# A change to a kernel

A Trainium2 kernel in Tile for eight cores. Each change is traced through the code before it is run; then its result is given, and at the end why.

## The inputs

From the reference program:

~~~python
kernel_name = 'mk_macaron_d1_jaxref_r4_acb5e0'
_drawn_inputs = setup_float32
def setup_float32(seed: int=0):
    np.random.seed(seed)
    _w = jnp.asarray
    def _L0_attn_setup():
        import jax, jax.numpy as jnp
        import numpy as np
        B, S, D, H = (2, 512, 256, 16)
        DK = D // H
        NEG = -65504.0
        key = jax.random.key(0)
        ks = jax.random.split(key, 5)
        scale = 1.0 / np.sqrt(D)
        return {'x': jax.random.normal(ks[0], (B, S, D), dtype=jnp.float32), 'W_q': jax.random.normal(ks[1], (D, D), dtype=jnp.float32) * scale, 'W_k': jax.random.normal(ks[2], (D, D), dtype=jnp.float32) * scale, 'W_v': jax.random.normal(ks[3], (D, D), dtype=jnp.float32) * scale, 'W_o': jax.random.normal(ks[4], (D, D), dtype=jnp.float32) * scale}
    _L0_attn_in = _L0_attn_setup()
    def _L0_ffn_setup():
        import jax, jax.numpy as jnp
        import numpy as np
        B, S, D = (4, 1024, 256)
        H = 1024
        RH = 256
        E = 16
        K = 2
        NS = 1
        def _swiglu(x, w1, w2, w3):
            return jax.nn.silu(x @ w1) * (x @ w2) @ w3
        key = jax.random.key(0)
        ks = jax.random.split(key, 9)
        s = 0.02
        return {'x': jax.random.normal(ks[0], (B, S, D), dtype=jnp.float32), 'router_w': jax.random.normal(ks[1], (D, E), dtype=jnp.float32) * s, 'expert_bias': jnp.zeros((E,), dtype=jnp.float32), 'shared_w1': jax.random.normal(ks[2], (NS, D, H), dtype=jnp.float32) * s, 'shared_w2': jax.random.normal(ks[3], (NS, D, H), dtype=jnp.float32) * s, 'shared_w3': jax.random.normal(ks[4], (NS, H, D), dtype=jnp.float32) * s, 'routed_w1': jax.random.normal(ks[5], (E, D, RH), dtype=jnp.float32) * s, 'routed_w2': jax.random.normal(ks[6], (E, D, RH), dtype=jnp.float32) * s, 'routed_w3': jax.random.normal(ks[7], (E, RH, D), dtype=jnp.float32) * s}
    _L0_ffn_in = _L0_ffn_setup()
    _d = {'L0_attn_x': _L0_attn_in['x'], 'L0_attn_W_q': _L0_attn_in['W_q'], 'L0_attn_W_k': _L0_attn_in['W_k'], 'L0_attn_W_v': _L0_attn_in['W_v'], 'L0_attn_W_o': _L0_attn_in['W_o'], 'L0_ffn_router_w': _L0_ffn_in['router_w'], 'L0_ffn_expert_bias': _L0_ffn_in['expert_bias'], 'L0_ffn_shared_w1': _L0_ffn_in['shared_w1'], 'L0_ffn_shared_w2': _L0_ffn_in['shared_w2'], 'L0_ffn_shared_w3': _L0_ffn_in['shared_w3'], 'L0_ffn_routed_w1': _L0_ffn_in['routed_w1'], 'L0_ffn_routed_w2': _L0_ffn_in['routed_w2'], 'L0_ffn_routed_w3': _L0_ffn_in['routed_w3']}
    _x0 = _d['L0_attn_x']
    _d['L0_attn_x'] = jax.random.normal(jax.random.fold_in(jax.random.key(0), 1), (8, 512, 256), dtype=_x0.dtype)
    del _x0
    return _d
def setup_float32(seed=0):
    import zlib
    import numpy as np
    out = dict(_drawn_inputs(seed))
    spreads = {'L0_ffn_expert_bias': (0.0, 0.54)}
    factors = {'L0_ffn_router_w': 5.86,
     'L0_ffn_routed_w1': 4.339,
     'L0_ffn_routed_w2': 4.295,
     'L0_ffn_routed_w3': 4.292}
    for name, (base, spread) in spreads.items():
        noise = np.random.default_rng([zlib.crc32(name.encode()), seed]).standard_normal(out[name].shape)
        drawn = base * np.exp(spread * noise) if base else spread * noise
        out[name] = jnp.asarray(drawn.astype(out[name].dtype))
    for name, factor in factors.items():
        out[name] = (out[name] * factor).astype(out[name].dtype)
    return out
def setup_inputs():
    return {k: jnp.asarray(v).astype(jnp.bfloat16) for k, v in setup_float32(0).items()}
~~~

## The kernel

This version passes the check below.

~~~python
import numpy as np
import concourse.bass as bass
import concourse.tile as tile
from concourse import mybir
F32 = mybir.dt.float32
BF = mybir.dt.bfloat16
FH = mybir.dt.float16
I32 = mybir.dt.int32
U32 = mybir.dt.uint32
ACT = mybir.ActivationFunctionType
ALU = mybir.AluOpType
AX = mybir.AxisListType
PSUM = bass.MemoryType.PSUM
def input_shard_spec():
    return {"L0_attn_x": (("core_a", "core_b", "hbm"), None, None)}
class K:
    pass
def layernorm(k, x):
    nc = k.nc
    st = k.small.tile([128, 4, 6], F32, name="bnst")
    mv = k.small.tile([128, 4, 2], F32, name="bnmv")
    for t in range(4):
        nc.vector.bn_stats(st[:, t], x[:, t])
        nc.vector.bn_aggr(mv[:, t], st[:, t])
    rstd = k.small.tile([128, 4], F32, name="rstd")
    nc.vector.tensor_scalar(rstd[:], mv[:, :, 1], 1e-5, None, op0=ALU.add)
    nc.gpsimd.tensor_tensor(rstd[:], rstd[:], k.mhalf[:, 0:4], op=ALU.pow)
    xn = k.work.tile([128, 4, 256], F32, name="xn")
    for t in range(4):
        nc.vector.tensor_scalar(xn[:, t], x[:, t], mv[:, t, 0:1], rstd[:, t : t + 1], op0=ALU.subtract, op1=ALU.mult)
    return xn, mv
def transpose_x(k, xn, low):
    nc = k.nc
    xT = k.work.tile([128, 2, 512], FH, name="xT")
    xL = k.work.tile([128, 2, 512], FH, name="xL") if low else None
    for d in range(2):
        ps = k.ps_m.tile([128, 512], F32, name="tp", tag="m")
        for t in range(4):
            nc.tensor.transpose(ps[:, t * 128 : (t + 1) * 128], xn[:, t, d * 128 : (d + 1) * 128], k.id32[:])
        nc.scalar.activation(xT[:, d], ps[:], ACT.Copy)
        if low:
            nc.vector.tensor_tensor(xL[:, d], ps[:], xT[:, d], op=ALU.subtract)
    return xT, xL
LIGHT = 64
NWIDE = 6
def ffn(k, x, ins, last=False, hook=None):
    nc, tc = k.nc, k.tc
    xn, mv = layernorm(k, x)
    warm = k.small.tile([1, 1], F32, name="warm")
    nc.scalar.activation(warm[:], mv[0:1, 0, 1:2], ACT.Silu)
    xT, xL = transpose_x(k, xn, True)
    xh = k.work.tile([128, 4, 256], FH, name="xh")
    nc.gpsimd.tensor_copy(xh[:], xn[:])
    y = k.ps_y.tile([128, 4, 256], F32, name="y")
    def up_half(w1, w2, g, pool=False, h=None):
        h1 = k.ps_h.tile([128, 512], F32, name="h1")
        h3 = k.ps_h.tile([128, 512], F32, name="h3")
        for d in range(2):
            nc.tensor.matmul(h1[:], w1(d), xT[:, d], start=(d == 0), stop=(d == 1))
        for d in range(2):
            nc.tensor.matmul(h3[:], w2(d), xT[:, d], start=(d == 0), stop=(d == 1))
        s = k.hs.tile([128, 512], FH, name="s")
        nc.scalar.activation(s[:], h1[:], ACT.Silu)
        if g is not None:
            s2 = k.hs.tile([128, 512], FH, name="s2")
            nc.vector.tensor_tensor(s2[:], s[:], g, op=ALU.mult)
            s = s2
        if h is None:
            h = k.hs.tile([128, 512], FH, name="h")
        if pool:
            u = k.hs.tile([128, 512], FH, name="u")
            nc.scalar.activation(u[:], h3[:], ACT.Copy)
            nc.gpsimd.tensor_tensor(h[:], u[:], s[:], op=ALU.mult)
        else:
            nc.vector.tensor_tensor(h[:], h3[:], s[:], op=ALU.mult)
        return h
    def down_half(h, w3, first=False, final=False):
        for t in range(4):
            nc.tensor.matmul(y[:, t], h[:, t * 128 : (t + 1) * 128], w3, start=(first and t % 2 == 0), stop=final,
                             skip_group_check=True)
    def shared_up(j, **kw):
        return up_half(lambda d: k.sw1[:, d, j * 128 : (j + 1) * 128], lambda d: k.sw2[:, d, j * 128 : (j + 1) * 128], None, **kw)
    def shared(j, first=False, pool=False):
        down_half(shared_up(j, pool=pool), k.sw3[:, j], first=first)
    lg = k.ps_m.tile([128, 4, 16], F32, name="lg", tag="m")
    for t in range(4):
        for i, (src, d) in enumerate(((xT, 0), (xT, 1), (xL, 0), (xL, 1))):
            nc.tensor.matmul(lg[:, t], src[:, d, t * 128 : (t + 1) * 128], k.rwb[:, d], start=(i == 0), stop=(i == 3))
    th = k.small.tile([128, 4, 16], F32, name="th")
    nc.scalar.activation(th[:], lg[:], ACT.Tanh, scale=0.5)
    sel = k.small.tile([128, 4, 16], F32, name="sel")
    nc.vector.scalar_tensor_tensor(sel[:], th[:], 0.5, k.bias[:], op0=ALU.mult, op1=ALU.add)
    m8 = k.small.tile([128, 4, 8], F32, name="m8")
    i8 = k.small.tile([128, 4, 8], U32, name="i8")
    for t in range(4):
        nc.vector.max_with_indices(m8[:, t], i8[:, t], sel[:, t])
    oh = k.small.tile([128, 2, 4, 16], FH, name="oh")
    nc.vector.tensor_tensor(oh[:], k.iota16[:].unsqueeze(1).unsqueeze(1).to_broadcast([128, 2, 4, 16]),
                            i8[:, :, 0:2].rearrange("p t c -> p c t").unsqueeze(3).to_broadcast([128, 2, 4, 16]), op=ALU.is_equal)
    ohs = k.small.tile([128, 4, 16], FH, name="ohs")
    nc.vector.tensor_tensor(ohs[:], oh[:, 0], oh[:, 1], op=ALU.add)
    cps = k.ps_m.tile([16, 32], F32, name="cps", tag="m")
    for t in range(4):
        nc.tensor.matmul(cps[:, 0:16], k.onesh[:, 0:16], ohs[:, t], start=(t == 0), stop=(t == 3))
    for t in range(4):
        nc.tensor.matmul(cps[:, 16:17], ohs[:, t], k.onesh[:, 0:1], start=(t == 0), stop=(t == 3))
    cnt = cps[:, 0:17]
    key = k.small.tile([16, 17], F32, name="key")
    nc.vector.tensor_scalar(key[:], cnt, LIGHT + 0.5, 64.0, op0=ALU.is_gt, op1=ALU.mult)
    nc.vector.scalar_tensor_tensor(key[:], key[:], -32.0, cnt, op0=ALU.add, op1=ALU.mult)
    nc.vector.tensor_tensor(key[:], key[:], k.iota17[:], op=ALU.subtract)
    gt = k.small.tile([16, 16], F32, name="gt")
    nc.vector.tensor_scalar(gt[:], key[:, 0:16], key[:, 16:17], None, op0=ALU.is_gt)
    slot = k.small.tile([16, 1], F32, name="slot")
    nc.vector.tensor_reduce(slot[:], gt[:], axis=AX.X, op=ALU.add)
    perm = k.small.tile([16, 16], FH, name="perm")
    nc.vector.tensor_scalar(perm[:], k.iota16[0:16, :], slot[:], None, op0=ALU.is_equal)
    ewl = k.small.tile([16, 3], FH, name="ewl")
    lt = k.small.tile([16, 1], F32, name="lt")
    nc.vector.tensor_scalar(lt[:], cnt[:, 16:17], LIGHT + 0.5, None, op0=ALU.is_lt)
    nc.vector.tensor_scalar(ewl[:, 0:1], cnt[:, 16:17], LIGHT + 0.5, None, op0=ALU.is_gt)
    nc.vector.scalar_tensor_tensor(ewl[:, 1:2], cnt[:, 16:17], 0.5, lt[:], op0=ALU.is_gt, op1=ALU.mult)
    eps_ = k.ps_m.tile([1, 32], F32, name="eps", tag="m")
    nc.tensor.matmul(eps_[:, 0:16], k.pidxh[0:16, :], perm[:], start=True, stop=True)
    nc.tensor.matmul(eps_[:, 16:18], k.onesh[0:16, 0:1], ewl[:, 0:2], start=True, stop=True)
    eid = k.small.tile([1, 32], I32, name="eid")
    nc.vector.tensor_copy(eid[:, 0:18], eps_[:, 0:18])
    rr = k.small.tile([1, 2], F32, name="rr")
    more = k.small.tile([1, 1], F32, name="more")
    nc.vector.tensor_scalar(more[:], eps_[:, 17:18], 8.5, None, op0=ALU.is_gt)
    nc.vector.tensor_scalar(rr[:, 0:1], eps_[:, 17:18], -1.0, 16.0, op0=ALU.mult, op1=ALU.add)
    nc.vector.tensor_scalar(rr[:, 0:1], rr[:, 0:1], 2.0, -float(NWIDE), op0=ALU.max, op1=ALU.add)
    nc.vector.tensor_scalar(rr[:, 1:2], eps_[:, 16:17], -1.0, 8.0, op0=ALU.mult, op1=ALU.add)
    nc.vector.tensor_scalar(rr[:], rr[:], more[:], None, op0=ALU.mult)
    nc.vector.tensor_scalar(eid[:, 18:19], rr[:, 0:1], float(NWIDE), None, op0=ALU.add)
    nc.vector.tensor_tensor(eid[:, 19:20], rr[:, 1:2], eps_[:, 16:17], op=ALU.add)
    nc.vector.tensor_tensor(eid[:, 20:21], eid[:, 18:19], eid[:, 19:20], op=ALU.is_lt)
    ew = {}
    for grp in ((12, 13, 14, 15), (0,), (8, 9, 10, 11), (1,), (2,), (3,), (4,), (5,)):
        rs = {}
        for names in (("routed_w1", "routed_w2"), ("routed_w3",)):
            for i in grp:
                if i not in rs:
                    rs[i] = nc.sync.value_load(eid[0:1, i : i + 1], min_val=0, max_val=15)
                for nm in names:
                    w = k.ew.tile([128, 2, 256], BF, name=f"e{nm}{i}")
                    nc.sync.dma_start(out=w[:], in_=ins["L0_ffn_" + nm][bass.ds(rs[i], 1)].rearrange("e (k p) h -> p (e k) h", p=128))
                    ew.setdefault(i, []).append(w)
    sg = k.small.tile([128, 4, 16], F32, name="sg")
    nc.gpsimd.tensor_scalar(sg[:], th[:], 0.5, 0.5, op0=ALU.mult, op1=ALU.add)
    gate = k.small.tile([128, 4, 16], FH, name="gate")
    nc.vector.tensor_tensor(gate[:], ohs[:], sg[:], op=ALU.mult)
    rk = k.ps_m.tile([128, 4, 16], F32, name="rk", tag="m")
    for t in range(4):
        for u in range(t):
            nc.tensor.matmul(rk[:, t], k.ones128[:], ohs[:, u], start=(u == 0), stop=False)
        nc.tensor.matmul(rk[:, t], k.tri[:], ohs[:, t], start=(t == 0), stop=True)
    rank = k.small.tile([128, 4, 16], FH, name="rank")
    nc.vector.tensor_tensor(rank[:], rk[:], ohs[:], op=ALU.mult)
    gT = k.work.tile([16, 512], FH, name="gT")
    rT = k.work.tile([16, 512], FH, name="rT")
    gps = k.ps_m.tile([16, 2, 512], FH, name="gps", tag="m")
    for c, src in enumerate((gate, rank)):
        for t in range(4):
            nc.tensor.transpose(gps[:, c, t * 128 : (t + 1) * 128], src[:, t], k.idh[:])
    nc.scalar.activation(gT[:], gps[:, 0], ACT.Copy)
    nc.vector.tensor_copy(rT[:], gps[:, 1])
    perml = k.small.tile([16, 16], FH, name="perml")
    nc.vector.tensor_scalar(perml[:], perm[:], lt[:], None, op0=ALU.mult)
    sps = k.ps_m.tile([128, 2, 4, 16], F32, name="sps", tag="m")
    for t in range(4):
        nc.tensor.matmul(sps[:, 0, t], rT[:, t * 128 : (t + 1) * 128], perm[:], start=True, stop=True)
        nc.tensor.matmul(sps[:, 1, t], gT[:, t * 128 : (t + 1) * 128], perml[:], start=True, stop=True)
    srt = k.small.tile([128, 2, 4, 16], FH, name="srt")
    nc.vector.tensor_copy(srt[:], sps[:])
    def expert(i):
        dense(ew[i], perm[:, i : i + 1])
    def dense(ws, pc):
        w1, w2, w3 = ws
        gp = k.ps_m.tile([128, 512], F32, name="gp", tag="m")
        nc.tensor.matmul(gp[:], pc.to_broadcast([16, 128]), gT[:], start=True, stop=True)
        g = k.hs.tile([128, 512], FH, name="g")
        nc.scalar.activation(g[:], gp[:], ACT.Copy)
        for j in range(2):
            h = up_half(lambda d: w1[:, d, j * 128 : (j + 1) * 128], lambda d: w2[:, d, j * 128 : (j + 1) * 128], g[:])
            down_half(h, w3[:, j])
    def lights(lo, n):
        st = {}
        L = LIGHT
        def pick():
            st["P"] = P = k.lt.tile([128, 4, 4, L], FH, name="P")
            st["G"] = G = k.lt.tile([128, 4, 4, L], FH, name="G")
            sh = [128, 4, n, L]
            nc.vector.tensor_tensor(P[:, :, 0:n], srt[:, 0, :, lo : lo + n].unsqueeze(3).to_broadcast(sh),
                                    k.iotaL[:].unsqueeze(1).unsqueeze(1).to_broadcast(sh), op=ALU.is_equal)
            nc.gpsimd.tensor_tensor(G[:, :, 0:n], P[:, :, 0:n], srt[:, 1, :, lo : lo + n].unsqueeze(3).to_broadcast(sh), op=ALU.mult)
        def gather():
            xg = k.ps_m.tile([128, 2, 4 * L], F32, name="xg", tag="m")
            for d in range(2):
                for t in range(4):
                    nc.tensor.matmul(xg[:, d, 0 : n * L], xh[:, t, d * 128 : (d + 1) * 128],
                                     st["P"][:, t, 0:n].rearrange("p e s -> p (e s)"), start=(t == 0), stop=(t == 3))
            st["xg"] = xs = k.lt.tile([128, 2, 4, L], FH, name="xs")
            nc.vector.tensor_copy(xs[:, :, 0:n].rearrange("p d e s -> p d (e s)"), xg[:, :, 0 : n * L])
        def flip():
            gt_ = k.ps_m.tile([128, 2, 512], FH, name="gt_", tag="m")
            for pr in range(n // 2):
                for t in range(4):
                    nc.tensor.transpose(gt_[:, pr, t * 128 : (t + 1) * 128],
                                        st["G"][:, t, pr * 2 : pr * 2 + 2].rearrange("p e s -> p (e s)"), k.idh[:])
            st["GT"] = GT = k.lt.tile([128, 2, 512], FH, name="GT")
            nc.scalar.activation(GT[:, 0 : n // 2], gt_[:, 0 : n // 2], ACT.Copy)
        def up():
            xs = st["xg"]
            h1 = k.ps_h.tile([128, 2, 4, L], F32, name="h1")
            h3 = k.ps_h.tile([128, 2, 4, L], F32, name="h3")
            for wi, h in ((0, h1), (1, h3)):
                for j in range(2):
                    for e in range(n):
                        for d in range(2):
                            nc.tensor.matmul(h[:, j, e], ew[lo + e][wi][:, d, j * 128 : (j + 1) * 128], xs[:, d, e],
                                             start=(d == 0), stop=(d == 1))
            s = k.hs.tile([128, 2, 4, L], FH, name="s")
            nc.scalar.activation(s[:, :, 0:n], h1[:, :, 0:n], ACT.Silu)
            st["h"] = h = k.hs.tile([128, 2, 4, L], FH, name="h")
            nc.vector.tensor_tensor(h[:, :, 0:n], h3[:, :, 0:n], s[:, :, 0:n], op=ALU.mult)
        def down():
            yy = k.ps_m.tile([128, 2, 256], F32, name="yy", tag="m")
            for pr in range(n // 2):
                for j in range(2):
                    for e in range(2):
                        nc.tensor.matmul(yy[e * L : (e + 1) * L, pr], st["h"][:, j, pr * 2 + e], ew[lo + pr * 2 + e][2][:, j],
                                         start=(j == 0), stop=(j == 1), skip_group_check=True)
            st["ys"] = ys = k.lt.tile([128, 2, 256], FH, name="ys")
            nc.vector.tensor_copy(ys[:, 0 : n // 2], yy[:, 0 : n // 2])
        def combine():
            for pr in range(n // 2):
                for t in range(4):
                    nc.tensor.matmul(y[:, t], st["GT"][:, pr, t * 128 : (t + 1) * 128], st["ys"][:, pr], start=False, stop=False,
                                     skip_group_check=True)
        return [pick, gather, flip, up, down, combine]
    for j in range(4):
        shared(j, first=(j == 0), pool=True)
    nwide = nc.values_load(eid[0:1, 16:17], min_val=0, max_val=16)
    rare = nc.values_load(eid[0:1, 20:21], min_val=0, max_val=1)
    la = lights(12, 4)
    lb = lights(8, 4)
    pick, gather, flip, up, down, combine = range(6)
    la[pick]()
    la[gather]()
    lb[pick]()
    lb[gather]()
    shared(4)
    la[flip]()
    lb[flip]()
    shared(5)
    la[up]()
    shared(6)
    la[down]()
    expert(0)
    la[combine]()
    lb[up]()
    if hook:
        hook()
    lb[down]()
    expert(1)
    lb[combine]()
    h7 = k.work.tile([128, 512], FH, name="h7")
    shared_up(7, h=h7)
    def wide(i):
        if i < NWIDE:
            with tc.If(nwide > i):
                expert(i)
                wide(i + 1)
    wide(2)
    with tc.If(rare > 0):
        lo = nc.values_load(eid[0:1, 18:19], min_val=2, max_val=15)
        hi = nc.values_load(eid[0:1, 19:20], min_val=0, max_val=15)
        with tc.For_i(lo, hi) as i:
            r = nc.sync.value_load(eid[0:1, bass.ds(i, 1)], min_val=0, max_val=15)
            ws = []
            for nm in ("routed_w1", "routed_w2", "routed_w3"):
                w = k.rare.tile([128, 2, 256], BF, name="r" + nm)
                nc.sync.dma_start(out=w[:], in_=ins["L0_ffn_" + nm][bass.ds(r, 1)].rearrange("e (k p) h -> p (e k) h", p=128))
                ws.append(w)
            pc = k.rare.tile([16, 1], FH, name="pc")
            nc.vector.tensor_copy(pc[:], perm[:, bass.ds(i, 1)])
            dense(ws, pc[:])
    down_half(h7, k.sw3[:, 7], final=True)
    if last:
        xo = k.work.tile([128, 4, 256], BF, name="xo")
    else:
        xo = k.res.tile([128, 4, 256], F32, name="xr")
    for t in range(4):
        nc.vector.scalar_tensor_tensor(xo[:, t], y[:, t], 0.5, x[:, t], op0=ALU.mult, op1=ALU.add)
    return xo
def attention(k, x):
    nc, tc = k.nc, k.tc
    xn, mv = layernorm(k, x)
    warm = k.small.tile([1, 1], F32, name="warm")
    nc.scalar.activation(warm[:], mv[0:1, 0, 0:1], ACT.Exp, scale=0.0)
    xT, _ = transpose_x(k, xn, False)
    qT = k.att.tile([128, 4, 512], FH, name="qT")
    kT = k.att.tile([128, 4, 512], FH, name="kT")
    qsq = k.att.tile([128, 4, 512], BF, name="qsq")
    ksq = k.att.tile([128, 4, 512], BF, name="ksq")
    def proj(g):
        for dst, w in ((qT, k.wq), (kT, k.wk)):
            ps = k.ps_m.tile([128, 512], F32, name="qk", tag="m")
            for d in range(2):
                nc.tensor.matmul(ps[:], w[:, d, g].rearrange("p j c -> p (j c)"), xT[:, d], start=(d == 0), stop=(d == 1))
            if dst is kT:
                nc.vector.tensor_scalar(dst[:, g], ps[:], k.c16[:], None, op0=ALU.add)
            elif g == 0:
                nc.scalar.activation(dst[:, g], ps[:], ACT.Copy)
            else:
                nc.vector.tensor_copy(dst[:, g], ps[:])
        nc.gpsimd.tensor_tensor(qsq[:, g], qT[:, g], qT[:, g], op=ALU.mult)
        nc.vector.tensor_tensor(ksq[:, g], kT[:, g], kT[:, g], op=ALU.mult)
    def units(b):
        u = []
        for gi in range(2):
            u.append([(jj, 0, gi, 0) for jj in range(2)])
            u.append([(jj, c0, gi, kt) for c0, kt in ((0, 1), (384, 3)) for jj in range(2)])
        u.append([(jj, gi * 256, gi, 2) for gi in range(2) for jj in range(2)])
        return u
    def diag(p, i):
        if i in (0, 2):
            return p[:, :, 0:128]
        if i in (1, 3):
            return p[:].rearrange("p j (s c) -> p j s c", s=4)[:, :, 0:4:3, :]
        return p[:].rearrange("p j (s c) -> p j s c", s=2)[:, :, :, 0:128]
    def scores(b, items, p):
        sp = k.ps_s.tile([128, 2, 512], F32, name="sp")
        for jj, c0, gi, kt in items:
            q0, g, j = kt * 128, b // 2 * 2 + gi, b % 2 * 2 + jj
            nc.tensor.matmul(sp[:, jj, c0 : c0 + 512 - q0], kT[32 * j : 32 * j + 32, g, q0 : q0 + 128],
                             qT[32 * j : 32 * j + 32, g, q0:], start=True, stop=True)
        nc.scalar.activation(p[:], sp[:], ACT.Exp, scale=0.25)
    v = k.v
    proj(0)
    first = [k.att.tile([128, 2, 512], BF, name=f"p{i}") for i in range(5)]
    for i, it in enumerate(units(0)):
        if i < 3:
            proj(i + 1)
        scores(0, it, first[i])
    nps = k.ps_m.tile([128, 2, 64], F32, name="nps", tag="m")
    for c, sq in enumerate((qsq, ksq)):
        for g in range(4):
            for t in range(4):
                i = g * 4 + t
                nc.tensor.matmul(nps[:, c, i * 4 : i * 4 + 4], sq[:, g, t * 128 : (t + 1) * 128], k.blk4[:], start=True, stop=True)
    nmx = k.small.tile([128, 2], F32, name="nmx")
    nc.vector.tensor_reduce(nmx[:], nps[:], axis=AX.X, op=ALU.max)
    nrow = k.ps_m.tile([1, 2, 128], F32, name="nrow", tag="m")
    for c in range(2):
        nc.tensor.matmul(nrow[:, c], nmx[:, c : c + 1], k.id32[:], start=True, stop=True)
    n2 = k.small.tile([1, 2], F32, name="n2")
    nc.vector.tensor_reduce(n2[:], nrow[:], axis=AX.X, op=ALU.max)
    nf = k.small.tile([1, 1], F32, name="nf")
    nc.vector.tensor_tensor(nf[:], n2[:, 0:1], n2[:, 1:2], op=ALU.mult)
    ni = k.small.tile([1, 1], I32, name="ni")
    nc.vector.tensor_scalar(ni[:], nf[:], 57600.0, None, op0=ALU.is_le)
    for t in range(4):
        ps = k.ps_m.tile([128, 256], F32, name="vp", tag="m")
        for d in range(2):
            nc.tensor.matmul(ps[:], xT[:, d, t * 128 : (t + 1) * 128], k.wv[:, d], start=(d == 0), stop=(d == 1))
        nc.vector.tensor_copy(v[:, t, :, 0:16], ps[:].rearrange("p (h c) -> p h c", h=16))
    safe = nc.values_load(ni[0:1, 0:1], min_val=0, max_val=1)
    with tc.If(safe == 0):
        mexp = k.att.tile([128, 4, 4, 4, 32], BF, name="mexp")
        nc.gpsimd.memset(mexp[:], 0.0)
        for t in range(4):
            n = (t + 1) * 128
            for g in range(4):
                for jp in range(2):
                    sp = k.ps_s.tile([128, 2, 512], F32, name="sp")
                    for jj in range(2):
                        nc.tensor.matmul(sp[:, jj, t * 128 : n], k.idb[:], k.cmask[:], start=True, stop=False)
                    for jj in range(2):
                        j = jp * 2 + jj
                        nc.tensor.matmul(sp[:, jj, t * 128 : n], qT[32 * j : 32 * j + 32, g, t * 128 : n],
                                         kT[32 * j : 32 * j + 32, g, t * 128 : n], start=False, stop=True)
                        if t:
                            nc.tensor.matmul(sp[:, jj, : t * 128], qT[32 * j : 32 * j + 32, g, t * 128 : n],
                                             kT[32 * j : 32 * j + 32, g, : t * 128], start=True, stop=True)
                    nc.vector.tensor_reduce(mexp[:, t, g, jp * 2 : jp * 2 + 2, 16], sp[:, :, :n], axis=AX.X, op=ALU.max, negate=True)
        for g in range(4):
            ps = k.ps_m.tile([128, 512], F32, name="mT", tag="m")
            for t in range(4):
                nc.tensor.matmul(ps[:, t * 128 : (t + 1) * 128], mexp[:, t, g].rearrange("p j c -> p (j c)"), k.idb[:], start=True, stop=True)
            nc.vector.tensor_tensor(qT[:, g], ps[:], qT[:, g], op=ALU.add)
        for i, it in enumerate(units(0)):
            scores(0, it, first[i])
    osb = k.att.tile([128, 4, 256], FH, name="osb")
    oT = k.att.tile([128, 2, 512], FH, name="oT")
    for b in range(4):
        o = k.ps_y.tile([128, 4, 2, 2, 17], F32, name="o")
        nc.tensor.matmul(o[:].rearrange("p t i j c -> p (t i j c)"), k.zero[:, 0:128], k.zero[:], start=True, stop=False, skip_group_check=True)
        for i, it in enumerate(units(b)):
            if b == 0:
                p = first[i]
            else:
                p = k.pp.tile([128, 2, 512], BF, name="p")
                scores(b, it, p)
            m = diag(p, i)
            sh = list(m.shape)
            tri = k.tri[:].unsqueeze(1)
            if len(sh) == 4:
                tri = tri.unsqueeze(1)
            nc.vector.tensor_tensor(m, m, tri.to_broadcast(sh), op=ALU.mult)
            for jj, c0, gi, kt in it:
                h = (b // 2 * 2 + gi) * 4 + b % 2 * 2 + jj
                for t in range(kt, 4):
                    c = c0 + (t - kt) * 128
                    nc.tensor.matmul(o[:, t, gi, jj], p[:, jj, c : c + 128], v[:, kt, h, 0:17], start=False, stop=(i == 4),
                                     skip_group_check=True)
        rl = k.small.tile([128, 4, 2, 2], F32, name="rl")
        nc.vector.reciprocal(rl[:], o[:, :, :, :, 16])
        for gi in range(2):
            h = (b // 2 * 2 + gi) * 4 + b % 2 * 2
            nc.vector.tensor_tensor(osb[:, :, h * 16 : h * 16 + 32].rearrange("p t (j c) -> p t j c", j=2), o[:, :, gi, :, 0:16],
                                    rl[:, :, gi].unsqueeze(3).to_broadcast([128, 4, 2, 16]), op=ALU.mult)
        if b % 2:
            d = b // 2
            ps = k.ps_m.tile([128, 512], FH, name="ot", tag="m")
            for t in range(4):
                nc.tensor.transpose(ps[:, t * 128 : (t + 1) * 128], osb[:, t, d * 128 : (d + 1) * 128], k.idh[:])
            nc.vector.tensor_copy(oT[:, d], ps[:])
    xo = k.res.tile([128, 4, 256], F32, name="xr")
    for t in range(4):
        ps = k.ps_m.tile([128, 256], F32, name="op", tag="m")
        for d in range(2):
            nc.tensor.matmul(ps[:], oT[:, d, t * 128 : (t + 1) * 128], k.wo[:, d], start=(d == 0), stop=(d == 1))
        nc.vector.tensor_tensor(xo[:, t], ps[:], x[:, t], op=ALU.add)
    return xo
def setup(k, ins):
    nc = k.nc
    c = k.const
    k.x0 = c.tile([128, 4, 256], BF, name="x0")
    for t in range(4):
        q = nc.sync if t < 2 else nc.scalar
        q.dma_start(out=k.x0[:, t], in_=ins["L0_attn_x"][0, t * 128 : (t + 1) * 128])
    k.rwb = rwb = c.tile([128, 2, 16], BF, name="rwb")
    nc.scalar.dma_start(out=rwb[:], in_=ins["L0_ffn_router_w"][:, :].rearrange("(k p) e -> p k e", p=128))
    bb = c.tile([128, 16], BF, name="bb")
    nc.scalar.dma_start(out=bb[:], in_=ins["L0_ffn_expert_bias"][:].unsqueeze(0).to_broadcast([128, 16]))
    k.sw1 = c.tile([128, 2, 1024], BF, name="sw1")
    nc.sync.dma_start(out=k.sw1[:], in_=ins["L0_ffn_shared_w1"][0].rearrange("(k p) h -> p k h", p=128))
    k.sw2 = c.tile([128, 2, 1024], BF, name="sw2")
    nc.sync.dma_start(out=k.sw2[:], in_=ins["L0_ffn_shared_w2"][0].rearrange("(k p) h -> p k h", p=128))
    k.sw3 = c.tile([128, 8, 256], BF, name="sw3")
    nc.sync.dma_start(out=k.sw3[:], in_=ins["L0_ffn_shared_w3"][0].rearrange("(j p) d -> p j d", p=128))
    k.wraw = c.tile([128, 4, 2, 256], BF, name="wraw")
    for i, nm in enumerate(("L0_attn_W_q", "L0_attn_W_k", "L0_attn_W_v", "L0_attn_W_o")):
        nc.scalar.dma_start(out=k.wraw[:, i], in_=ins[nm][:, :].rearrange("(k p) d -> p k d", p=128))
    idi = c.tile([128, 128], F32, name="idi")
    nc.vector.memset(idi[:], 1.0)
    k.id32 = c.tile([128, 128], F32, name="id32")
    nc.gpsimd.affine_select(k.id32[:], idi[:], pattern=[[1, 128]], compare_op=ALU.is_equal, fill=0.0, base=0, channel_multiplier=-1)
    k.mhalf = c.tile([128, 4], F32, name="mhalf")
    nc.vector.memset(k.mhalf[:], -0.5)
    k.idh = c.tile([128, 128], FH, name="idh")
    nc.vector.tensor_copy(k.idh[:], k.id32[:])
    k.iota17 = c.tile([16, 17], F32, name="iota17")
    k.iota16 = c.tile([128, 16], F32, name="iota16")
    nc.gpsimd.iota(k.iota16[:], pattern=[[1, 16]], base=0, channel_multiplier=0, allow_small_or_imprecise_dtypes=True)
    pi = c.tile([128, 1], I32, name="pi")
    nc.gpsimd.iota(pi[:], pattern=[[1, 1]], base=0, channel_multiplier=1)
    k.pidxh = c.tile([128, 1], FH, name="pidxh")
    nc.vector.tensor_copy(k.pidxh[:], pi[:])
    nc.vector.tensor_copy(k.iota17[:, 0:16], k.iota16[0:16, :])
    nc.vector.tensor_copy(k.iota17[:, 16:17], pi[0:16, :])
    k.onesh = c.tile([128, 32], FH, name="onesh")
    nc.vector.memset(k.onesh[:], 1.0)
    k.ones128 = c.tile([128, 128], FH, name="ones128")
    nc.vector.memset(k.ones128[:], 1.0)
    k.bias = c.tile([128, 4, 16], F32, name="bias")
    nc.vector.tensor_scalar(k.bias[:], bb[:].unsqueeze(1).to_broadcast([128, 4, 16]), 0.5, None, op0=ALU.add)
    k.tri = c.tile([128, 128], BF, name="tri")
    nc.gpsimd.affine_select(k.tri[:], idi[:], pattern=[[1, 128]], compare_op=ALU.is_ge, fill=0.0, base=0, channel_multiplier=-1)
    k.iotaL = c.tile([128, LIGHT], FH, name="iotaL")
    nc.gpsimd.iota(k.iotaL[:], pattern=[[1, LIGHT]], base=1, channel_multiplier=0, allow_small_or_imprecise_dtypes=True)
    k.pi = pi
def setup_attention(k):
    nc = k.nc
    c = k.const
    k.idb = c.tile([128, 128], BF, name="idb")
    nc.vector.tensor_copy(k.idb[:], k.id32[:])
    k.zero = c.tile([128, 272], FH, name="zero")
    nc.gpsimd.memset(k.zero[:], 0.0)
    k.cmask = c.tile([128, 128], BF, name="cmask")
    nc.gpsimd.affine_select(k.cmask[:], k.zero[:, 0:128], pattern=[[-1, 128]], compare_op=ALU.is_ge, fill=-1e30, base=0, channel_multiplier=1)
    k.c16 = c.tile([128, 1], F32, name="c16")
    pj = c.tile([128, 1], I32, name="pj")
    nc.vector.tensor_scalar(pj[:], k.pi[:], 31, None, op0=ALU.bitwise_and)
    nc.vector.tensor_scalar(k.c16[:], pj[:], 16.0, None, op0=ALU.is_equal)
    k.blk4 = c.tile([128, 4], BF, name="blk4")
    nc.vector.memset(k.blk4[:], 0.0)
    for j in range(4):
        nc.vector.memset(k.blk4[32 * j : 32 * j + 16, j : j + 1], 1.0)
    k.v = c.tile([128, 4, 16, 32], FH, name="v")
    nc.gpsimd.memset(k.v[:], 1.0)
    k.wq = c.tile([128, 2, 4, 4, 32], BF, name="wq")
    k.wk = c.tile([128, 2, 4, 4, 32], BF, name="wk")
    k.wv = c.tile([128, 2, 256], BF, name="wv")
    k.wo = c.tile([128, 2, 256], BF, name="wo")
    nc.gpsimd.memset(k.wq[:], 0.0)
    nc.gpsimd.memset(k.wk[:], 0.0)
    for i, dst in ((0, k.wq), (1, k.wk), (2, k.wv), (3, k.wo)):
        for d in range(2):
            ps = k.ps_m.tile([128, 256], BF, name="wt", tag="m")
            for kk in range(2):
                nc.tensor.transpose(ps[:, kk * 128 : (kk + 1) * 128], k.wraw[:, i, kk, d * 128 : (d + 1) * 128], k.idb[:])
            if i < 2:
                nc.vector.tensor_copy(dst[:, d, :, :, 0:16], ps[:].rearrange("p (g j c) -> p g j c", g=4, j=4))
            else:
                nc.vector.tensor_copy(dst[:, d], ps[:])
def kernel(tc, ins, outs):
    nc = tc.nc
    k = K()
    k.nc, k.tc = nc, tc
    with (
        tc.tile_pool(name="const", bufs=1) as k.const,
        tc.tile_pool(name="ew", bufs=1) as k.ew,
        tc.tile_pool(name="rare", bufs=1) as k.rare,
        tc.tile_pool(name="small", bufs=2) as k.small,
        tc.tile_pool(name="work", bufs=1) as k.work,
        tc.tile_pool(name="res", bufs=2) as k.res,
        tc.tile_pool(name="out", bufs=1) as outp,
    ):
        with (
            tc.tile_pool(name="hs", bufs=3) as k.hs,
            tc.tile_pool(name="lt", bufs=2) as k.lt,
            tc.tile_pool(name="ps_m", bufs=2, space=PSUM) as k.ps_m,
        ):
            setup(k, ins)
            x = k.x0
            with (
                tc.tile_pool(name="ps_h", bufs=2, space=PSUM) as k.ps_h,
                tc.tile_pool(name="ps_y", bufs=1, space=PSUM) as k.ps_y,
            ):
                x = ffn(k, x, ins, hook=lambda: setup_attention(k))
            with (
                tc.tile_pool(name="att", bufs=1) as k.att,
                tc.tile_pool(name="pp", bufs=3) as k.pp,
                tc.tile_pool(name="ps_s", bufs=2, space=PSUM) as k.ps_s,
                tc.tile_pool(name="ps_y2", bufs=2, space=PSUM) as k.ps_y,
            ):
                x = attention(k, x)
            with (
                tc.tile_pool(name="ps_h2", bufs=2, space=PSUM) as k.ps_h,
                tc.tile_pool(name="ps_y3", bufs=1, space=PSUM) as k.ps_y,
            ):
                xo = ffn(k, x, ins, last=True)
        every = outp.tile([128, 8, 1024], BF, name="every")
        with tc.collective(replica_groups=[list(range(8))], shared_outs=[every[:]], sems=1) as cc:
            (recv,) = cc.sems
            cc.remote_dma_broadcast_einops(every[:], xo[:].rearrange("p t d -> p (t d)"), remote_sem=recv, repeat="R p f -> S p R f")
            cc.wait_inc(recv, 16, acquire=[every[:]])
        nc.sync.dma_start(out=outs[0][:, :, :].rearrange("r (t p) d -> p r t d", p=128),
                          in_=every[:].rearrange("p r (t d) -> p r t d", t=4))
~~~

## The check

Each version is built for the chip and then run in the instruction-level simulator with its race detector on. The run must end, and the outputs must be finite and agree with the reference within bounds. A version can fail by a data race, a semaphore race, a deadlock, NaN or inf, wrong values, a read of memory that it has not written, or a refusal by the build. The simulator fills memory that was never written with NaN and refuses most reads of bytes that still belong to an earlier tile. Tile gives a tile its slot at its first write; tiles of one tag take their slots in the order in which the code first writes them, while other ready work may be reordered; a deadlock over slots is found when the kernel is built.

## Change 1, to the kernel above

~~~diff
--- before.py
+++ after.py
@@ -2,6 +2,7 @@
 import concourse.bass as bass
 import concourse.tile as tile
 from concourse import mybir
+from concourse.libnrt import PhysicalAddress, get_dma_mask_from_physical, logical_to_physical_core_id
 F32 = mybir.dt.float32
 BF = mybir.dt.bfloat16
 FH = mybir.dt.float16
@@ -125,15 +126,13 @@
     nc.tensor.matmul(eps_[:, 16:18], k.onesh[0:16, 0:1], ewl[:, 0:2], start=True, stop=True)
     eid = k.small.tile([1, 32], I32, name="eid")
     nc.vector.tensor_copy(eid[:, 0:18], eps_[:, 0:18])
-    rr = k.small.tile([1, 2], F32, name="rr")
-    more = k.small.tile([1, 1], F32, name="more")
-    nc.vector.tensor_scalar(more[:], eps_[:, 17:18], 8.5, None, op0=ALU.is_gt)
-    nc.vector.tensor_scalar(rr[:, 0:1], eps_[:, 17:18], -1.0, 16.0, op0=ALU.mult, op1=ALU.add)
-    nc.vector.tensor_scalar(rr[:, 0:1], rr[:, 0:1], 2.0, -float(NWIDE), op0=ALU.max, op1=ALU.add)
-    nc.vector.tensor_scalar(rr[:, 1:2], eps_[:, 16:17], -1.0, 8.0, op0=ALU.mult, op1=ALU.add)
-    nc.vector.tensor_scalar(rr[:], rr[:], more[:], None, op0=ALU.mult)
-    nc.vector.tensor_scalar(eid[:, 18:19], rr[:, 0:1], float(NWIDE), None, op0=ALU.add)
-    nc.vector.tensor_tensor(eid[:, 19:20], rr[:, 1:2], eps_[:, 16:17], op=ALU.add)
+    more = k.small.tile([1, 2], F32, name="more")
+    nc.vector.tensor_scalar(more[:, 0:1], eps_[:, 17:18], 8.5, None, op0=ALU.is_gt)
+    nc.vector.tensor_scalar(more[:, 1:2], eps_[:, 16:17], -1.0, 8.0, op0=ALU.mult, op1=ALU.add)
+    lo = k.small.tile([1, 1], F32, name="lo")
+    nc.vector.tensor_scalar(lo[:], eps_[:, 17:18], -1.0, 16.0, op0=ALU.mult, op1=ALU.add)
+    nc.vector.tensor_scalar(eid[:, 18:19], lo[:], float(NWIDE), 2.0, op0=ALU.min, op1=ALU.max)
+    nc.vector.scalar_tensor_tensor(eid[:, 19:20], more[:, 1:2], more[:, 0:1], eps_[:, 16:17], op0=ALU.mult, op1=ALU.add)
     nc.vector.tensor_tensor(eid[:, 20:21], eid[:, 18:19], eid[:, 19:20], op=ALU.is_lt)
     ew = {}
     for grp in ((12, 13, 14, 15), (0,), (8, 9, 10, 11), (1,), (2,), (3,), (4,), (5,)):
@@ -516,6 +515,27 @@
                 nc.vector.tensor_copy(dst[:, d, :, :, 0:16], ps[:].rearrange("p (g j c) -> p g j c", g=4, j=4))
             else:
                 nc.vector.tensor_copy(dst[:, d], ps[:])
+def gather_out(k, xo, every, out):
+    nc, tc = k.nc, k.tc
+    dst = out[:, :, :].rearrange("r (t p) d -> r p t d", p=128)
+    q = [nc.sync, nc.scalar]
+    nc.sync.dma_start(out=dst[0], in_=xo[:])
+    with tc.collective(replica_groups=[list(range(8))], shared_outs=[every[:]], sems=7) as cc:
+        for arm in tc.SwitchCoreId([mybir.EngineType.Pool]):
+            rank = arm.logical % 8
+            root = PhysicalAddress.from_phys(
+                logical_to_physical_core_id(arm.logical - rank, arm.node_id_4), node_id=arm.node_id_4)
+            if rank:
+                cc.remote_dma(every[:, rank - 1], xo[:].rearrange("p t d -> p (t d)"), remote_sem=cc.sems[rank - 1],
+                              pid=root.pnc, routing_id=root.rid,
+                              dma_engine_mask=get_dma_mask_from_physical(arm.pa.phys, root.phys))
+            else:
+                cc.wait_entry_barrier(synchronizes=[every[:]])
+                for r in range(1, 8):
+                    src = logical_to_physical_core_id(arm.logical + r, arm.node_id_4)
+                    cc.wait_inc(cc.sems[r - 1], get_dma_mask_from_physical(src, root.phys).bit_count(), acquire=[every[:, r - 1]])
+    for r in range(1, 8):
+        q[r % 2].dma_start(out=dst[r], in_=every[:, r - 1].rearrange("p (t d) -> p t d", t=4))
 def kernel(tc, ins, outs):
     nc = tc.nc
     k = K()
@@ -529,6 +549,7 @@
         tc.tile_pool(name="res", bufs=2) as k.res,
         tc.tile_pool(name="out", bufs=1) as outp,
     ):
+        every = outp.tile([128, 7, 1024], BF, name="every")
         with (
             tc.tile_pool(name="hs", bufs=3) as k.hs,
             tc.tile_pool(name="lt", bufs=2) as k.lt,
@@ -553,10 +574,4 @@
                 tc.tile_pool(name="ps_y3", bufs=1, space=PSUM) as k.ps_y,
             ):
                 xo = ffn(k, x, ins, last=True)
-        every = outp.tile([128, 8, 1024], BF, name="every")
-        with tc.collective(replica_groups=[list(range(8))], shared_outs=[every[:]], sems=1) as cc:
-            (recv,) = cc.sems
-            cc.remote_dma_broadcast_einops(every[:], xo[:].rearrange("p t d -> p (t d)"), remote_sem=recv, repeat="R p f -> S p R f")
-            cc.wait_inc(recv, 16, acquire=[every[:]])
-        nc.sync.dma_start(out=outs[0][:, :, :].rearrange("r (t p) d -> p r t d", p=128),
-                          in_=every[:].rearrange("p r (t d) -> p r t d", t=4))
+        gather_out(k, xo, every, outs[0])
~~~

### Trace

1. The hunks in order.
 - An import of `PhysicalAddress`, `get_dma_mask_from_physical` and `logical_to_physical_core_id`.
 - Rare-loop bounds: tag `rr` goes, `more` becomes [1,2], tag `lo` [1,1] is new, and `eid[:, 18:20]` is computed differently.
 - `gather_out`: seven semaphores, `every` [128,7,1024], a Pool switch by core id, eight output DMAs.
 - `every` is created before the inner pools, with 7 slots in place of 8.
 - The broadcast, its `wait_inc(recv, 16)` and the single output DMA are removed.

2. Meaning of the bounds. `ewl[:, 0]` marks experts above 64 tokens (H of them), and `ewl[:, 1]` marks those with 1 to 64 (L of them). The key sorts heavy experts first, then empty ones, then lights. Heavies fill slots 0..H-1 and lights fill 16-L..15. Fixed code covers slots 0, 1 and 8..15 (lights only), and `wide` covers heavies in slots 2..5.

3. Old and new `lo` by hand.
 - L=5: the old is 6 + 0 = 6; the new is min(11,6)=6, max 2, giving 6.
 - L=9: the old is 7; the new is 6.
 - L=10: both give 6.
 - L=15: both give max(1,2)=2.
 Only L=9 differs. There slot 6 is heavy (H=7) or empty. A heavy slot 6 lies outside `wide`, so adding it is right. An empty one has zero gates, so `dense` adds zero. No slot is added twice, since `wide` stops at 5 and lo >= H whenever lo < 6.

4. `hi` is (8-H)*more + H: 8 for L >= 9, otherwise H, as before. The new `scalar_tensor_tensor` reads `more[:, 1:2]` and scalar `more[:, 0:1]` from SBUF at partition 0, and one tensor from PSUM. The Trainium skill's PSUM page allows VectorE at most one PSUM tensor input, so this is legal. Both columns of `more` are written by two earlier lines. All values are small integers, exact in I32.

5. Does the name `lo` collide? The tile is consumed at `eid[:, 18:19]`, before `lo = nc.values_load(...)` rebinds it. `lights(lo, n)` has its own parameter. No stale reader remains, and nothing reads `rr` now.

6. Space. `every` takes 7*1024*2 = 14336 bytes per partition against 16384 before. If the earlier creation makes it live together with everything else, a rough total is const 31, ew 42, rare 3, small 5, work 15, res 8, hs 15, lt 16, att 34, pp 6 and every 14 KiB, about 190 of 208 usable. The larger pools fit with more than 5 KiB over.

7. Sender arms. For rank 1 the target is `every[:, 0]` with `cc.sems[0]`; for rank 4, `every[:, 3]` with `sems[3]`; for rank 7, `every[:, 6]` with `sems[6]`. Source and destination are both [128, 1024] BF. The regions are disjoint, so two senders never write the same bytes.

8. Root arm. It waits `cc.sems[r - 1]` for r = 1..7, each for the bit count of `get_dma_mask_from_physical(src, root.phys)`. The sender passes the mask built from `(arm.pa.phys, root.phys)`, and `src` for r is the physical id of that sender, so both sides use one mask. Could the count pass early? One semaphore has one DMA, so no other transfer can fill it. The DMA page says each participating engine posts its +1 after its data; whether the remote form adds exactly one per mask bit is not printed. The pairing is at least consistent.

9. Can a remote write arrive before the root's `every` is free? No other tile uses `outp`, and nothing else writes `every`, so an early arrival hits no earlier data. The root calls `wait_entry_barrier(synchronizes=[every[:]])`; the senders' side of the barrier is inside `cc.remote_dma`, whose lines are left out.

10. Source lifetime. `xo` is written by VectorE and read by the remote DMA and by `dst[0]`. It sits in `work`, still open when `gather_out` runs, with no later writer. Tile orders the reads after the `scalar_tensor_tensor` writes.

11. Root stores. `dst[0]` comes from `xo`, and `dst[1]`..`dst[7]` from `every[:, 0]`..`every[:, 6]`. `dst[r]` is [128,4,256] and the rearranged source matches. Alternating SP and ACT queues touch disjoint rows. The acquire on each `every[:, r - 1]` gives Tile the edge that replaces the removed wait. On the root, row r therefore holds rank r's rows, as the broadcast version gave.

12. What do ranks 1 to 7 store? The loop after the switch is unconditional. On rank 3, `every[:, 0]` was written by nobody, so `dst[1]` gets NaN fill, and `dst[0]` gets rank 3's own rows. Those seven copies are certainly not the answer. It matters if the check compares every core's output, or if the simulator refuses a DMA of filled memory. The stated rules fill such memory with NaN and refuse bytes of an earlier tile; `every` has bytes of its own, so no earlier tile's data is read. Which cores' outputs are compared is not printed.

13. Weighing. The bounds arithmetic, shapes, space and semaphore pairing close. The riskiest new access is the unconditional read of `every` on ranks 1 to 7: NaN there is certain, but it reaches only those cores' private output copies. The design uses rank 0 alone as destination, which is coherent only if rank 0's output is the one compared; there `cc.wait_inc(..., acquire=[every[:, r - 1]])` closes the access. The forecast is a narrow pass, with NaN in the other cores' outputs, met as their first stores run, as the main alternative.

Verdict before the run: it passes the check (chance of passing: 58 in 100).

### Result

The version read memory that it had not written, or went out of bounds.

~~~text
concourse.bass_interp.WorkerFailure: Worker process crashed during simulation: 3 (exit code 1)
Worker 3 raised RuntimeError: Attempt to read data for sbuf tensor every_115 (id: 6) accessed memory that's uninitialized
~~~

## Why change 1 failed

Another version passed the same check. Against the failing version:

~~~diff
--- before.py
+++ after.py
@@ -519,9 +519,9 @@
     nc, tc = k.nc, k.tc
     dst = out[:, :, :].rearrange("r (t p) d -> r p t d", p=128)
     q = [nc.sync, nc.scalar]
-    nc.sync.dma_start(out=dst[0], in_=xo[:])
+    ET = mybir.EngineType
     with tc.collective(replica_groups=[list(range(8))], shared_outs=[every[:]], sems=7) as cc:
-        for arm in tc.SwitchCoreId([mybir.EngineType.Pool]):
+        for arm in tc.SwitchCoreId([ET.Pool, ET.SP, ET.Activation]):
             rank = arm.logical % 8
             root = PhysicalAddress.from_phys(
                 logical_to_physical_core_id(arm.logical - rank, arm.node_id_4), node_id=arm.node_id_4)
@@ -531,11 +531,11 @@
                               dma_engine_mask=get_dma_mask_from_physical(arm.pa.phys, root.phys))
             else:
                 cc.wait_entry_barrier(synchronizes=[every[:]])
+                nc.sync.dma_start(out=dst[0], in_=xo[:])
                 for r in range(1, 8):
                     src = logical_to_physical_core_id(arm.logical + r, arm.node_id_4)
                     cc.wait_inc(cc.sems[r - 1], get_dma_mask_from_physical(src, root.phys).bit_count(), acquire=[every[:, r - 1]])
-    for r in range(1, 8):
-        q[r % 2].dma_start(out=dst[r], in_=every[:, r - 1].rearrange("p (t d) -> p t d", t=4))
+                    q[r % 2].dma_start(out=dst[r], in_=every[:, r - 1].rearrange("p (t d) -> p t d", t=4))
 def kernel(tc, ins, outs):
     nc = tc.nc
     k = K()
~~~

The stores of the received slots stand after the switch, outside every arm: `q[r % 2].dma_start(out=dst[r], in_=every[:, r - 1]...)`. So all eight cores run them. Only rank 0's `every` is ever written: each sender passes `pid=root.pnc`, and only the `else` arm announces counts with `cc.wait_inc`. On ranks 1 to 7 nothing writes `every`. Worker 3's message names the tensor `every_115` and a read of uninitialized SBUF. The stores of `every[:, 0]`, `every[:, 1]` and so on are the only printed reads of it; which slot's store tripped is not named.

The deciding rule is the check's refusal of unwritten memory, stated by the message; that no line writes those bytes on ranks 1 to 7 is settled by the code.

The repair moves `dst[0]` and the seven stores into the `else` arm and widens the switch to `ET.SP, ET.Activation`, the engines that issue them. That is a cure: only the core that holds the data reads it.

On a chip the DMA would not fault by any rule printed. Ranks 1 to 7 would store leftover SBUF bytes into `out`. Whether that harms depends on whether those cores' `out` is private or used, which no line or skill page settles.

The trace in hindsight. Step 12 found the place: "On rank 3, `every[:, 0]` was written by nobody". It also asked whether the simulator refuses such a read, but then listed only the NaN fill and the refusal of an earlier tile's bytes, and left the case to whose output is compared. Its "`dst[1]` gets NaN fill" is false, because the read itself was refused. The stated check makes "a read of memory that it has not written" a failure by itself, on any core, so the printed text decided the case. Step 13 repeated the error with "NaN there is certain" and by saying that it "reaches only those cores' private output copies"; privacy is printed nowhere.

Step 8 treats `cc.wait_inc` as a wait of the root arm. It executes nothing by default; the later reads of `every[:, r - 1]` carry the wait, and after the join the root's stores would wait for the largest count. Its pairing of masks stands.

Step 2's claim that `wide` covers heavies in slots 2..5 matches `wide(2)` and `if i < NWIDE`. Recounted, only L=9 changes `lo` (7 to 6), as stated.

To carry over. When a collective that filled a buffer on every core is changed to fill it on one root, and nothing else writes that buffer on the other cores, check that each later read of that buffer is run by the root alone, as inside its arm; an unconditional DMA out of the unwritten SBUF buffer on the other cores fails this check whatever their outputs are worth.
